# A change to a kernel

A Trainium2 kernel in raw Bass. Each change is traced through the code before it is run; then its result is given, and at the end why.

## The inputs

From the reference program:

~~~python
kernel_name = 'mk_gnn_resnorm_d1_gnn_r8_36cd62'
_drawn_inputs = setup_inputs
def setup_inputs(seed: int=0):
    np.random.seed(seed)
    _w = jnp.asarray
    def _rec_inputs():
        import jax
        import jax.numpy as jnp
        _gk = jax.random.key(seed)
        x = -0.000202 + 1 * jax.random.normal(jax.random.fold_in(_gk, 1), (12500, 128), jnp.float32)
        _s = jax.random.randint(jax.random.fold_in(_gk, 2), (100000,), 0, 12500, jnp.int32)
        _d = jax.random.randint(jax.random.fold_in(_gk, 3), (100000,), 0, 12500, jnp.int32)
        _loop = jnp.arange(12500, dtype=jnp.int32)
        src = jnp.concatenate([_s, _d, _loop])
        dst = jnp.concatenate([_d, _s, _loop])
        _o = jnp.argsort(dst, stable=True)
        src = src[_o]
        dst = dst[_o]
        edge_attr_128 = -4.21973e-05 + 0.999841 * jax.random.normal(jax.random.fold_in(_gk, 11), (212500, 128), jnp.float32)
        return (x, src, dst, edge_attr_128)
    x, src, dst, edge_attr_128 = _rec_inputs()
    def _L0_gnn_setup():
        import jax, jax.numpy as jnp
        import numpy as np
        NUM_HEADS = 8
        BN_EPS = 1e-05
        ATTN_EPS = 1e-06
        key = jax.random.key(seed)
        N, E, D = (6250, 75000, 128)
        ks = jax.random.split(key, 7)
        s = 1.0 / np.sqrt(D).astype(np.float32)
        return {'x': jax.random.normal(ks[0], (N, D), jnp.float32), 'edge_attr': jax.random.normal(ks[1], (E, D), jnp.float32), 'WQ': jax.random.normal(ks[2], (D, D), jnp.float32) * s, 'WK': jax.random.normal(ks[3], (D, D), jnp.float32) * s, 'WV': jax.random.normal(ks[4], (D, D), jnp.float32) * s, 'WE': jax.random.normal(ks[5], (D, D), jnp.float32) * s, 'bn_gamma': jnp.ones((D,), jnp.float32), 'bn_beta': jnp.zeros((D,), jnp.float32), 'edge_index': jax.random.randint(ks[6], (2, E), 0, N, dtype=jnp.int32)}
    _L0_gnn_all = _L0_gnn_setup()
    _L0_gnn_in = {k: v for k, v in _L0_gnn_all.items() if k in ('WQ', 'WK', 'WV', 'WE', 'bn_gamma', 'bn_beta')}
    del _L0_gnn_all
    return {'x': x, 'src': src, 'dst': dst, 'edge_attr_128': edge_attr_128, 'L0_gnn_WQ': _L0_gnn_in['WQ'], 'L0_gnn_WK': _L0_gnn_in['WK'], 'L0_gnn_WV': _L0_gnn_in['WV'], 'L0_gnn_WE': _L0_gnn_in['WE'], 'L0_gnn_bn_gamma': _L0_gnn_in['bn_gamma'], 'L0_gnn_bn_beta': _L0_gnn_in['bn_beta']}
def setup_inputs(seed=0):
    import zlib
    import numpy as np
    out = dict(_drawn_inputs(seed))
    spreads = {'L0_gnn_bn_gamma': (1.0, 0.2), 'L0_gnn_bn_beta': (0.0, 0.1)}
    factors = {}
    for name, (base, spread) in spreads.items():
        noise = np.random.default_rng([zlib.crc32(name.encode()), seed]).standard_normal(out[name].shape)
        drawn = base * np.exp(spread * noise) if base else spread * noise
        out[name] = jnp.asarray(drawn.astype(out[name].dtype))
    for name, factor in factors.items():
        out[name] = (out[name] * factor).astype(out[name].dtype)
    return out
~~~

## The kernel

This version passes the check below. Parts that the changes do not touch are left out, as marked.

~~~python
P = 128
HEADS = 8
TILES = 4
EG = P * TILES
WIN = 42
PARTS = 3
ROWS = WIN * PARTS
SLOTS = 16
EARS = 8
HEAD = 3
NB = 512
BLK = 480
LAG = 5
SHIFT = 8
REACH = 640
HALF = 128
FAR = -(1 << 20)
E_REAL = 212500
BN_EPS = 1e-5
ATTN_EPS = 1e-6
LN_EPS = 1e-5
def build(nc, x, xT, src, dst, first, edgeT, wq, wk, wv, we, gamma, beta, out):
# ... lines 23 to 26 left out
    ALU = mybir.AluOpType
    ACT = mybir.ActivationFunctionType
    AX = mybir.AxisListType
    ds = bass.ds
    N, D = out.shape
    NX = xT.shape[1]
    NG = edgeT.shape[0]
    NT = NG * TILES
    E = E_REAL
    DH = D // HEADS
    KV = 2 * D
    TURNS = NG // SLOTS
    LAST_TILES = -(-(E - (NG - 1) * EG) // P)
    CHUNKS = -(-N // NB)
    SWEEP = -(-N // (2 * HALF))
    NPAD = SWEEP * 2 * HALF
    LASTB = N - (TURNS - 1) * BLK
    MOST = LASTB // TILES
    ZW = BLK + REACH + WIN
    PIECE = TILES * KV
    PIECES = -(-N // PIECE)
    LOADS = [(0, 512), (512, 1024), (1024, 2048), (2048, 4096), (4096, 6144), (6144, 8192), (8192, 10240), (10240, N)]
    assert D == P and NG % SLOTS == 0 and ROWS <= P and NT == src.shape[1] and LASTB <= NB and (N - (CHUNKS - 1) * NB) % TILES == 0
    assert REACH + WIN <= 2 * BLK and NX == (TURNS + 1) * BLK and PIECES + 2 < SLOTS and LASTB % TILES == 0
    with ExitStack() as ctx:
        def sb(name, shape, dt=F32):
            return ctx.enter_context(nc.sbuf_tensor(name, shape, dt))
        def bank(name):
            return ctx.enter_context(nc.psum_tensor(name, [P, 512], F32))
        def sem(name):
            return ctx.enter_context(nc.semaphore(name))
        kv_rows = nc.dram_tensor("kv_rows", (N, KV), F32).ap()
        q_rows = nc.dram_tensor("q_rows", (NX, PARTS * D), BF16).ap()
        q_parts = q_rows.rearrange("n (k d) -> (n k) d", k=PARTS)
        z_far = nc.dram_tensor("z_far", (HEADS, N), F32).ap()
        ohT_ps = bank("ohT_ps")
        qe_ps = [bank(f"qe_ps{b}") for b in range(2)]
        eh_ps = [bank(f"eh_ps{b}") for b in range(2)]
        agg_ps = [bank(f"agg_ps{b}") for b in range(2)]
        aux_ps = bank("aux_ps")
        ohT_b = ohT_ps[:, :].bitcast(BF16)[0:ROWS, 0:EG]
        ZROWS = 3 * 32 + HEADS
        msg_ps = [agg_ps[b][:, 0:WIN] for b in range(2)]
# ... lines 70 to 73 left out
        score_ps = [qe_ps[b][:, 0:TILES * HEADS] for b in range(2)]
# ... lines 75 to 78 left out
        ring = sb("ring", [P, SLOTS * PIECE])
        kv = ring[:, :].rearrange("p (s j d) -> p s j d", s=SLOTS, j=TILES)
        ea = sb("ea", [P, EARS, EG])
        src_t = sb("src_t", [P, NT], I32)
# ... lines 83 to 85 left out
        ident = sb("ident", [P, P])
# ... lines 87 to 92 left out
        w_kv = sb("w_kv", [P, KV])
# ... lines 94 to 104 left out
        onehot_b = sb("onehot_b", [P, 4, TILES, ROWS], BF16)
        onehot = sb("onehot", [P, 8, TILES, WIN])
        kq = sb("kq", [P, TILES, D])
        ssum = sb("ssum", [P, TILES * HEADS])
        sclip = sb("sclip", [P, 2, TILES * HEADS])
        score = sb("score", [P, 2, TILES * HEADS])
        xq = sb("xq", [P, BLK])
        q_st = sb("q_st", [P, 2, TILES, PARTS, D], BF16)
        q_rest = sb("q_rest", [P, TILES, D])
        z_live = sb("z_live", [P, ZW])
        z_add = sb("z_add", [HEADS, NB])
        xs = sb("xs", [P, NB])
        z_eps = sb("z_eps", [P, TILES * HEADS])
        z_rec = sb("z_rec", [P, TILES * HEADS])
        z_wide = sb("z_wide", [P, TILES * HEADS, DH])
# ... lines 120 to 126 left out
        ZP = 80
        zeros = ea[0:ZP, 0:3, :].rearrange("p s e -> p (s e)")[:, 0:HEADS * N // ZP]
        base_i = ring[:, (SLOTS - 1) * PIECE:(SLOTS - 1) * PIECE + NG + SLOTS].bitcast(I32)
        hi_i = ring[:, (SLOTS - 2) * PIECE:(SLOTS - 2) * PIECE + NG].bitcast(I32)
        mid_i = ring[:, (SLOTS - 2) * PIECE + NG:(SLOTS - 2) * PIECE + 2 * NG].bitcast(I32)
        KVB = 12
        xT_late = ring
        y_one = ea[:, 0:4, :]
        y_sum = ea[:, 4:8, :]
        y_sq = [z_wide[:, :, :].rearrange("p q d -> p (q d)"), kq[:, :, :].rearrange("p j d -> p (j d)")]
        BANKS = len(yT_ps)
        PAIRS = TURNS // 2
        o_rows = ring[:, (SLOTS - 2) * PIECE:SLOTS * PIECE].rearrange("p (s j d) -> p s j d", s=4, j=TILES)
        ident_zero = sem("ident_zero")
        consts_made = sem("consts_made")
        consts_cast = sem("consts_cast")
        w_landed = sem("w_landed")
        wqe_landed = sem("wqe_landed")
        idx_landed = [sem(f"idx_landed{k}") for k in range(2)]
# ... lines 146 to 148 left out
        proj_ready = sem("proj_ready")
        proj_low = sem("proj_low")
        proj_high = sem("proj_high")
        kv_stored = [sem(f"kv_stored{s}") for s in range(KVB)]
# ... lines 153 to 167 left out
        q_mid = sem("q_mid")
        q_lo = sem("q_lo")
        q_stored = sem("q_stored")
        ea_landed = [sem(f"ea_landed{s}") for s in range(EARS)]
        win_landed = [sem(f"win_landed{s}") for s in range(EARS)]
        kv_landed = [sem(f"kv_landed{s}") for s in range(SLOTS)]
        onehot_done = sem("onehot_done")
        onehot_cast = sem("onehot_cast")
        ohT_ready = sem("ohT_ready")
        ohT_copied = sem("ohT_copied")
        qe_ready = sem("qe_ready")
        eh_ready = sem("eh_ready")
        kq_done = sem("kq_done")
# ... lines 181 to 185 left out
        msg_done = sem("msg_done")
# ... lines 187 to 200 left out
        st_begun = sem("st_begun")
# ... lines 202 to 216 left out
        st_stored = sem("st_stored")
        st_src, st_dst, st_safe = (sb(f"st_{k}", [P, TILES], I32) for k in ("src", "dst", "safe"))
# ... lines 219 to 226 left out
        late_landed = [sem(f"late_landed{k}") for k in range(PIECES)]
# ... lines 228 to 230 left out
        y_done = sem("y_done")
# ... lines 232 to 237 left out
        out_stored = [sem(f"out_stored{s}") for s in range(4)]
        def strays(eng, before, group_body, after):
            eng.wait_ge(stray_known, 1)
            count = eng.value_load(stray_i[0:1, 0:1], min_val=0, max_val=E)
            with eng.If(count > 0):
                before()
                with eng.Fori(0, NG) as g:
                    group_body(g)
                after()
        def group(t, u, k=0):
            return t + (u + k) // SLOTS, (u + k) % SLOTS, t * SLOTS + u + k
        def early(n, count):
            return isinstance(n, int) and n < count
        def twice(turn, s):
            return turn * (SLOTS // EARS) + s // EARS + 1
        def rows_of(table, c):
            return table[c * NB:c * NB + nodes_of(c) * TILES, :].rearrange("(p j) d -> p j d", j=TILES)
        def pieces_of(parts):
            whole = parts - parts % 16
            return [(0, whole), (whole, parts)] if parts % 16 and parts < 120 else [(0, parts)]
        def stores_into(s):
            return 16 * sum(len(pieces_of(nodes_of(c))) for c in range(s, CHUNKS, KVB))
        def load_of(c):
            end = c * NB + nodes_of(c) * TILES
            return next(k for k, (_, hi) in enumerate(LOADS) if end <= hi)
        def nodes_of(c):
            return min(P, (N - c * NB) // TILES)
        def size_of(k):
            return BLK if isinstance(k, int) and k < TURNS - 1 else LASTB
        def out_pieces(k):
            parts = size_of(k) // TILES
            return [(0, parts)] if k < TURNS - 1 else [(0, parts - parts % 16), (parts - parts % 16, parts)]
        block = ctx.enter_context(nc.Block())
        @block.sync
        def _(sp):
            for k, w in enumerate((wk, wv)):
                sp.dma_start(w_kv[:, k * D:(k + 1) * D], w).then_inc(w_landed, 16)
            for k, (lo, hi) in enumerate(LOADS):
                sp.dma_start(xT_early[:, lo:hi], xT[:, lo:hi]).then_inc(x_landed[k], 16)
                if k == 1:
                    sp.wait_ge(zeros_made, 1)
                    sp.dma_start(z_far.rearrange("h n -> (h n)").rearrange("(p c) -> p c", p=ZP), zeros).then_inc(z_zeroed, 16)
                if k == 0:
                    for to, w in ((w_q, wq), (we_sb, we)):
                        sp.dma_start(to[:, :], w).then_inc(wqe_landed, 16)
                if k == 2:
                    sp.dma_start(dst_t, dst).then_inc(ends_landed, 16)
                    sp.dma_start(first_t[:, :], first.rearrange("(a g) -> a g", a=1).to_broadcast([P, NG])).then_inc(ends_landed, 16)
            sp.dma_start(src_t[:, 0:SLOTS * TILES], src[:, 0:SLOTS * TILES]).then_inc(idx_landed[0], 16)
            sp.dma_start(src_t[:, SLOTS * TILES:NT], src[:, SLOTS * TILES:NT]).then_inc(idx_landed[1], 16)
            sp.dma_start(gam[:, :], gamma.rearrange("(d a) -> d a", a=1)).then_inc(gb_landed, 16)
            sp.dma_start(bet[:, :], beta.rearrange("(d a) -> d a", a=1)).then_inc(gb_landed, 16)
            def q_block(n0):
                return q_rows[ds(n0, BLK), :].rearrange("(p j) d -> p j d", j=TILES)
            for c in range(CHUNKS):
                s, parts = c % KVB, nodes_of(c)
                sp.wait_ge(proj_low, c + 1)
                sp.wait_ge(proj_high, c + 1)
                for lo, hi in pieces_of(parts):
                    sp.dma_start(rows_of(kv_rows, c)[lo:hi], kv[lo:hi, s, :, :]).then_inc(kv_stored[s], 16)
                if c in (4, 5):
                    sp.wait_ge(q_lo, c - 3)
                    sp.dma_start(q_block((c - 4) * BLK), q_st[0:BLK // TILES, c - 4].rearrange("p j k d -> p j (k d)")).then_inc(q_stored, 16)
            def stray_loads(g):
                sp.wait_ge(st_begun, g + 1)
                sp.dma_start(st_ea, edgeT[ds(g, 1), :, :].rearrange("a d e -> (a d) e")).then_inc(st_loaded, 16)
                for to, ends in ((st_src, src), (st_dst, dst)):
                    sp.dma_start(to[:, :], ends[:, ds(g * TILES, TILES)]).then_inc(st_loaded, 16)
            def store_far():
                sp.wait_ge(st_begun, NG + 1)
                sp.wait_ge(z_zeroed, 16)
                sp.dma_start(z_far, st_z[:, 0:N]).then_inc(st_stored, 16)
                sp.wait_ge(st_stored, 16)
            strays(sp, lambda: None, stray_loads, store_far)
            sp.wait_ge(inside_done, 1)
            def load_edges(t, u):
                _, s, n = group(t, u)
                if not early(n, EARS):
                    sp.wait_ge(eh_ready, n - EARS + 1)
                sp.dma_start(ea[:, s % EARS, :], edgeT[ds(n, 1), :, :].rearrange("a d e -> (a d) e")).then_inc(ea_landed[s % EARS], 16)
            def load_range(t, u):
                _, s, n = group(t, u)
                node = sp.value_load(first_t[0:1, ds(n, 1)], min_val=0, max_val=N - WIN)
                if not early(n, EARS):
                    sp.wait_ge(qe_ready, n - EARS + 1)
                sp.dma_start(q_win[:, s % EARS, :], q_parts[ds(node * PARTS, ROWS), :]).then_inc(win_landed[s % EARS], 16)
            def load_finished_z(t, n0, size):
                sp.wait_ge(z_turned, t)
                sp.dma_start(z_add[:, 0:size], z_far[:, ds(n0, size)]).then_inc(fin_z, 16)
            def load_finished_x(t, n0, size):
                sp.wait_ge(h_done, t)
                sp.dma_start(xs[:, 0:size], xT[:, ds(n0, size)]).then_inc(fin_x, 16)
            def edge_turn(t):
                turn = t if isinstance(t, int) else None
                for u in range(SLOTS):
                    if u == 0:
                        sp.wait_ge(q_stored, 16 * (t + 2) if turn != TURNS - 1 else 16 * (TURNS + 1))
                        if turn != TURNS - 1:
                            if turn != 0:
                                sp.wait_ge(q_ready, t + 2)
                            sp.dma_start(xq[:, :], xT[:, ds(t * BLK + 2 * BLK, BLK)]).then_inc(xq_landed, 16)
                    if u == 8 and turn != 0:
                        load_finished_x(t, t * BLK - BLK, BLK)
                        load_finished_z(t, t * BLK - BLK, BLK)
                    load_edges(t, u)
                    load_range(t, u)
                    if u == 14 and turn != TURNS - 1:
                        sp.wait_ge(q_lo, t + 3)
                        sp.dma_start(q_block(t * BLK + 2 * BLK), q_st[0:BLK // TILES, 0].rearrange("p j k d -> p j (k d)")).then_inc(q_stored, 16)
# ... lines 347 to 351 left out
            for u in range(PIECES):
                if u == 0:
                    load_finished_z(TURNS, (TURNS - 1) * BLK, LASTB)
                if u == PIECES - 1:
                    load_finished_x(TURNS, (TURNS - 1) * BLK, LASTB)
                sp.wait_ge(agg_ready, NG - SLOTS + u + 1)
                lo, hi = u * PIECE, min(N, (u + 1) * PIECE)
                sp.dma_start(xT_late[:, lo:hi], xT[:, lo:hi]).then_inc(late_landed[u], 16)
            for k in range(TURNS):
                s, size = k % 4, size_of(k)
                sp.wait_ge(o_done, k + 1)
                rows = out[k * BLK:k * BLK + size, :].rearrange("(p j) d -> p j d", j=TILES)
                for lo, hi in out_pieces(k):
                    sp.dma_start(rows[lo:hi], o_rows[lo:hi, s]).then_inc(out_stored[s], 16)
            for s in range(4):
                sp.wait_ge(out_stored[s], 16 * sum(len(out_pieces(k)) for k in range(s, TURNS, 4)))
        @block.gpsimd
        def _(pool):
            nc.gpsimd.memset(ident[:, :], 0.0).then_inc(ident_zero, 1)
            nc.gpsimd.memset(zeros, 0.0).then_inc(zeros_made, 1)
            pool.wait_ge(ident_zero, 1)
            nc.gpsimd.affine_select(out=ident[:, :], in_=ident[:, :], compare_op=ALU.not_equal, fill=1.0, base=0,
                                    pattern=[[-1, P]], channel_multiplier=1).then_inc(consts_made, 1)
            nc.gpsimd.iota(iota_i[:, :], pattern=[[1, HALF]], base=0, channel_multiplier=0).then_inc(consts_made, 1)
            nc.gpsimd.iota(base_i, pattern=[[BLK, TURNS + 1], [0, SLOTS]], base=-BLK, channel_multiplier=0).then_inc(consts_made, 1)
            def stray_gathers(g):
                pool.wait_ge(st_loaded, 48 * (g + 1))
                pool.wait_ge(st_bounded, g + 1)
                pool.sem_inc(st_gathering, 1)
                for j in range(TILES):
                    for rows, ends, to in ((kv_rows, st_src, st_kv), (x, st_safe, st_x)):
                        pool.indirect_dma_start(
                            out=to[:, j, :], out_offset=None, in_=rows,
                            in_offset=bass.IndirectOffsetOnAxis(ap=ends[:, j:j + 1], axis=0),
                        ).then_inc(st_gathered, 16)
            def strays_over():
                pool.wait_ge(st_begun, NG + 1)
                pool.wait_ge(st_stored, 16)
            for s in range(KVB):
                pool.wait_ge(kv_stored[s], stores_into(s))
            def gather(n):
                s = n % SLOTS
                if n == 0:
                    pool.wait_ge(idx_landed[0], 16)
                if n == SLOTS:
                    pool.wait_ge(idx_landed[1], 16)
                if n >= SLOTS:
                    pool.wait_ge(agg_ready, n - SLOTS + 1)
                for j in range(TILES if n < NG - 1 else LAST_TILES):
                    pool.indirect_dma_start(
                        out=kv[:, s, j, :], out_offset=None, in_=kv_rows,
                        in_offset=bass.IndirectOffsetOnAxis(ap=src_t[:, n * TILES + j:n * TILES + j + 1], axis=0),
                    ).then_inc(kv_landed[s], 16)
            for n in range(HEAD):
                gather(n)
            strays(pool, lambda: None, stray_gathers, strays_over)
            for n in range(HEAD, NG):
                gather(n)
            for k in range(TURNS):
                size = size_of(k)
                for u in range(k * BLK // PIECE, (k * BLK + size - 1) // PIECE + 1):
                    pool.wait_ge(late_landed[u], 16)
                pool.wait_ge(y1_done, k + 1)
                if k >= 4:
                    pool.wait_ge(yT_ready, k - 3)
                by_tile = y_sum[:, k % 4, 0:size].rearrange("d (j p) -> d p j", j=TILES)
                y_in, x_in = (a.rearrange("d (p j) -> d p j", j=TILES) for a in (y_one[:, k % 4, 0:size], xT_late[:, k * BLK:k * BLK + size]))
                nc.gpsimd.tensor_tensor(by_tile, y_in, x_in, ALU.add).then_inc(y_done, 1)
        @block.scalar
        def _(act):
            def highest(k, b, q, parts):
                act.wait_ge(q_ready, k + 1)
                whole = q[0:parts, :].rearrange("p (j d) -> p j d", j=TILES)
                nc.scalar.copy(q_st[0:parts, b, :, 0, :], whole).then_inc(q_hi, 1)
            def middle(k, b, rest, parts):
                act.wait_ge(q_rem, k + 1)
                nc.scalar.copy(q_st[0:parts, b, :, 1, :], rest[0:parts]).then_inc(q_mid, 1)
            QP = BLK // TILES
            for c in range(CHUNKS):
# ... lines 431 to 439 left out
                if c == 2:
                    middle(0, 0, q_rest, QP)
                    middle(1, 1, kq, QP)
            def stray_activations(g):
                act.wait_ge(st_turned, g + 1)
                nc.scalar.copy(st_xT, aux_ps[:, :]).then_inc(st_copied, 1)
                act.wait_ge(st_clip, g + 1)
                nc.scalar.activation(score[:, 0, :], sclip[:, 1, :], ACT.Exp).then_inc(st_exp, 1)
                act.wait_ge(st_added, (g + 1) * SWEEP)
            strays(act, lambda: None, stray_activations, lambda: act.wait_ge(st_begun, NG + 1))
            act.wait_ge(st_begun, 1)
            def triple(t, u, k):
                _, s, n = group(t, u, k)
                act.wait_ge(onehot_done, n + 1)
                if not early(n, 4):
                    act.wait_ge(ohT_ready, n - 3)
                thrice = onehot[:, s % 8].unsqueeze(3).to_broadcast([P, TILES, WIN, PARTS])
                nc.scalar.copy(onehot_b[:, s % 4].rearrange("p j (w k) -> p j w k", k=PARTS), thrice).then_inc(onehot_cast, 1)
            def turned(t, u, k):
                _, s, n = group(t, u, k)
                act.wait_ge(ohT_ready, n + 1)
                if not early(n, 2):
                    act.wait_ge(qe_ready, n - 1)
                nc.scalar.copy(ohT[:, s % 2, :], ohT_b).then_inc(ohT_copied, 1)
            def exponent(t, u):
                _, s, n = group(t, u)
                act.wait_ge(clip_done, n + 1)
                nc.scalar.activation(score_ps[s % 2], sclip[:, s % 2, :], ACT.Exp).then_inc(exp_done, 1)
                if not early(n, 2):
                    act.wait_ge(agg_ready, n - 1)
                nc.scalar.activation(score[:, s % 2, :], sclip[:, s % 2, :], ACT.Exp).then_inc(score_kept, 1)
            def z_shift(t, parts):
                act.wait_ge(z_turned, t + 1)
                nc.scalar.activation(z_eps[0:parts, :], zT_ps[0:parts, :], ACT.Identity, bias=eps_attn[0:parts, :]).then_inc(z_shifted, 1)
            def z_spread(t, parts):
                act.wait_ge(zr_done, t)
                wide = z_rec[0:parts, :].unsqueeze(2).to_broadcast([parts, TILES * HEADS, DH])
                nc.scalar.copy(z_wide[0:parts], wide).then_inc(zw_done, 1)
            def edge_turn(t):
                turn = t if isinstance(t, int) else None
                left = SLOTS if turn == TURNS - 1 else 2 * SLOTS
                for u in range(SLOTS):
                    exponent(t, u)
                    if u + 3 < left:
                        triple(t, u, 3)
                    if u + 2 < left:
                        turned(t, u, 2)
                    if turn != TURNS - 1:
                        if u == 2:
                            highest(t + 2, 0, aux_ps, QP)
                        if u == 4:
                            middle(t + 2, 0, q_rest, QP)
                    if turn != 0:
                        if u == 8:
                            z_shift(t, QP)
                        if u == 10:
                            z_spread(t, QP)
            for u in range(3):
                triple(0, u, 0)
            for u in range(2):
                turned(0, u, 0)
            edge_turn(0)
            with act.Fori(1, TURNS - 1) as t:
                edge_turn(t)
            edge_turn(TURNS - 1)
            z_shift(TURNS, LASTB // TILES)
            z_spread(TURNS, LASTB // TILES)
            act.wait_ge(bn_step, 1)
            nc.scalar.activation(bn[:, 2:3], bn[:, 1:2], ACT.Sqrt, bias=eps_bn[:, :]).then_inc(bn_std, 1)
            def norm_nodes(k, blocks):
                act.wait_ge(bn_step, 5)
                if k >= 4:
                    act.wait_ge(y_done, k + blocks - 4)
                size = size_of(k)
                h = acc[:, k * BLK:k * BLK + blocks * size].rearrange("d (b n) -> d b n", b=blocks)
                nc.scalar.activation(y_one[:, k % 4:k % 4 + blocks, 0:size], h, ACT.Identity, scale=bn[:, 4:5], bias=bn[:, 6:7]).then_inc(y1_done, blocks)
            def square(k):
                parts = size_of(k) // TILES
                act.wait_ge(yT_ready, k + 1)
                if k >= 2:
                    act.wait_ge(yvar_done, k - 1)
                nc.scalar.activation(y_sq[k % 2][0:parts, :], yT_ps[k % BANKS][0:parts, :], ACT.Square).then_inc(ysq_done, 1)
            def y_std(i):
                act.wait_ge(yvar_done, 2 * i + 2)
                nc.scalar.activation(ystd[0:MOST, i % 2, :], ysq[0:MOST, i % 2, :], ACT.Sqrt, bias=eps_ln[0:MOST, :], scale=1.0 / D).then_inc(ystd_done, 1)
# ... lines 525 to 537 left out
        def _(pe):
            QP = BLK // TILES
            def project_q(q, rows, size):
                for j in range(TILES):
                    last = pe.matmul(q[0:size // TILES, j * D:(j + 1) * D], rows[:, j:size:TILES], w_q[:, :], start=True, stop=True)
                last.then_inc(q_ready, 1)
# ... lines 544 to 563 left out
            def stray_products(g):
# ... lines 565 to 575 left out
                def sweep(v):
                    pe.wait_ge(st_onehots, g * SWEEP + v + 1)
                    for j in range(TILES):
                        pe.matmul(qe_ps[0][:, 0:2 * HALF], st_kv[:, j, D:KV], st_onehot[:, j, :], start=(j == 0), stop=(j == TILES - 1))
                    for j in range(TILES):
                        op = pe.matmul(qe_ps[1][0:HEADS, 0:2 * HALF], score[:, 0, j * HEADS:(j + 1) * HEADS], st_onehot[:, j, :], start=(j == 0), stop=(j == TILES - 1))
                    op.then_inc(st_summed, 1)
                with pe.Fori(0, SWEEP) as v:
                    sweep(v)
            strays(pe, lambda: None, stray_products, lambda: pe.wait_ge(st_begun, NG + 1))
            pe.wait_ge(st_begun, 1)
            pe.wait_ge(zps_clear, 4)
            pe.wait_ge(consts_cast, 1)
            pe.wait_ge(wqe_landed, 32)
            pe.sem_inc(z_turned, 1)
            def turns(t, u, k):
                _, s, n = group(t, u, k)
                pe.wait_ge(onehot_cast, n + 1)
                if not early(n, 1):
                    pe.wait_ge(ohT_copied, n)
                for j in range(TILES):
                    last = pe.transpose(ohT_b[:, j * P:(j + 1) * P], onehot_b[:, s % 4, j, :], ident_b[:, :])
                last.then_inc(ohT_ready, 1)
            def spread_q(t, u, k):
                turn, s, n = group(t, u, k)
# ... lines 601 to 607 left out
            def edge_product(t, u, k):
                turn, s, n = group(t, u, k)
                pe.wait_ge(ea_landed[s % EARS], 16 * twice(turn, s))
                if not early(n, 2):
                    pe.wait_ge(prod_done, n - 1)
                for j in range(TILES):
                    last = pe.matmul(eh_ps[s % 2][:, j * P:(j + 1) * P], ea[:, s % EARS, j * P:(j + 1) * P], we_sb[:, :], start=True, stop=True)
                last.then_inc(eh_ready, 1)
            def sum_range(t, u):
                _, s, n = group(t, u)
                pe.wait_ge(onehot_done, n + 1)
                pe.wait_ge(score_kept, n + 1)
                pe.wait_ge(msg_done, n + 1)
                if not early(n, 2):
                    pe.wait_ge(agg_added, n - 1)
                for j in range(TILES):
                    pe.matmul(msg_ps[s % 2], kv[:, s, j, D:KV], onehot[:, s % 8, j, :], start=(j == 0), stop=(j == TILES - 1))
                for j in range(TILES):
                    last = pe.matmul(z_ps[s % 2][32 * j:32 * j + HEADS, :], score[:, s % 2, j * HEADS:(j + 1) * HEADS], onehot[:, s % 8, j, :], start=True, stop=True)
                last.then_inc(agg_ready, 1)
            def turn_z(t, added, parts):
                pe.wait_ge(fin_z, 16 * t)
                pe.wait_ge(agg_added, added)
                for j in range(TILES):
                    to = zT_ps[0:parts, j * HEADS:(j + 1) * HEADS]
                    pe.matmul(to, z_live[0:ZROWS, j * parts:(j + 1) * parts], gather8[0:ZROWS, :], start=True, stop=False)
                    last = pe.matmul(to, z_add[:, j * parts:(j + 1) * parts], ident[0:HEADS, 0:HEADS], start=False, stop=True)
                last.then_inc(z_turned, 1)
            def turn_last_z(parts):
                pe.wait_ge(far_added, 1)
                pe.wait_ge(agg_added, NG)
                for j in range(TILES):
                    last = pe.matmul(zT_ps[0:parts, j * HEADS:(j + 1) * HEADS], z_live[0:ZROWS, j * parts:(j + 1) * parts], gather8[0:ZROWS, :], start=True, stop=True)
                last.then_inc(z_turned, 1)
            def turn_back(t, parts):
                pe.wait_ge(zw_done, t)
                for j in range(TILES):
                    quarter = z_wide[0:parts, j * HEADS:(j + 1) * HEADS, :].rearrange("p h d -> p (h d)")
                    last = pe.transpose(aux_ps[:, j * parts:(j + 1) * parts], quarter, ident[0:parts, 0:parts])
                last.then_inc(rT_turned, 1)
            def edge_turn(t):
                turn = t if isinstance(t, int) else None
                left = SLOTS if turn == TURNS - 1 else 2 * SLOTS
                for u in range(SLOTS):
                    if u + 2 < left:
                        turns(t, u, 2)
                    if u + 1 < left:
                        spread_q(t, u, 1)
                        edge_product(t, u, 1)
                    if u == 1 and turn != TURNS - 1:
                        pe.wait_ge(xq_landed, 16 * (t + 1))
                        project_q(aux_ps, xq, BLK)
                    if turn != 0:
                        if u == 7:
                            turn_z(t, t * SLOTS + LAG, QP)
                        if u == 12:
                            turn_back(t, QP)
                    sum_range(t, u)
# ... lines 666 to 684 left out
        def _(dve):
            QP = BLK // TILES
# ... lines 687 to 697 left out
            def remainder(k, b, q, rest, parts):
                dve.wait_ge(q_hi, k + 1)
                whole = q[0:parts, :].rearrange("p (j d) -> p j d", j=TILES)
                nc.vector.tensor_tensor(rest[0:parts], whole, q_st[0:parts, b, :, 0, :], ALU.subtract).then_inc(q_rem, 1)
            def lowest(k, b, rest, parts):
                dve.wait_ge(q_mid, k + 1)
                nc.vector.tensor_tensor(q_st[0:parts, b, :, 2, :], rest[0:parts], q_st[0:parts, b, :, 1, :], ALU.subtract).then_inc(q_lo, 1)
            def clear(c):
                hi = c * NB + nodes_of(c) * TILES if c < CHUNKS - 1 else NPAD
                nc.vector.memset(acc[:, c * NB:hi], 0.0).then_inc(acc_clear, 1)
# ... lines 708 to 753 left out
            def weigh(v_room, room, done):
                v = v_room.rearrange("p j (h d) -> p j h d", d=DH)
                wide = room.rearrange("p (j h) -> p j h", j=TILES).unsqueeze(3).to_broadcast([P, TILES, HEADS, DH])
                nc.vector.tensor_tensor(v, v, wide, ALU.mult).then_inc(done, 1)
            def stray_clear():
                for s in range(KVB):
                    dve.wait_ge(kv_stored[s], stores_into(s))
                nc.vector.memset(st_z, 0.0).then_inc(st_cleared, 1)
                dve.wait_ge(st_cleared, 1)
            def stray_sums(g):
                STEPS = 8
# ... lines 765 to 786 left out
                KEYS = 2 * (SWEEP + 1)
# ... lines 788 to 791 left out
                def sweep(v):
# ... lines 793 to 805 left out
                    for key in (st_key, st_key_hi):
                        nc.vector.tensor_scalar(key[:, :], key[:, :], -2.0 * HALF, None, ALU.add).then_inc(st_keyed, 1)
                with dve.Fori(0, SWEEP) as v:
                    sweep(v)
                dve.wait_ge(st_keyed, (g + 1) * (KEYS + 1))
                dve.sem_inc(st_begun, 1)
            dve.sem_inc(st_begun, 1)
            strays(dve, stray_clear, stray_sums, lambda: None)
            dve.sem_inc(h_done, 1)
            def one_hot(t, u, k, b):
                _, s, n = group(t, u, k)
                if not early(n, 8):
                    dve.wait_ge(agg_ready, n - 7)
                    dve.wait_ge(onehot_cast, n - 7)
                places = places_ps[b].unsqueeze(1).to_broadcast([P, TILES, WIN])
                rel = rel_t[:, ds(n * TILES, TILES)].unsqueeze(2).to_broadcast([P, TILES, WIN])
                nc.vector.tensor_tensor(onehot[:, s % 8], places, rel, ALU.is_equal).then_inc(onehot_done, 1)
            def range_of(t, u, k):
                _, _, n = group(t, u, k)
                return dve.value_load(first_t[0:1, ds(n, 1)], min_val=0, max_val=N - WIN)
# ... lines 826 to 846 left out
            def z_reciprocal(t, parts):
                dve.wait_ge(z_shifted, t)
                nc.vector.reciprocal(z_rec[0:parts, :], z_eps[0:parts, :]).then_inc(zr_done, 1)
            def attend(t, n0, size):
                dve.wait_ge(rT_turned, t)
                m = acc[:, ds(n0, size)]
                nc.vector.tensor_tensor(m, m, aux_ps[:, 0:size], ALU.mult).then_inc(att_done, 1)
            def add_x(t, n0, size):
                dve.wait_ge(fin_x, 16 * t)
                dve.wait_ge(att_done, t)
                h = acc[:, ds(n0, size)]
                nc.vector.tensor_tensor(h, h, xs[:, 0:size], ALU.add).then_inc(h_done, 1)
            def measure(t, n0, size):
                dve.wait_ge(h_done, t + 1)
                nc.vector.bn_stats(hstat[:, ds(t - 1, 1), :].rearrange("p a s -> p (a s)"), acc[:, ds(n0, size)]).then_inc(hstat_done, 1)
            def edge_turn(t):
                turn = t if isinstance(t, int) else None
                left = SLOTS if turn == TURNS - 1 else 2 * SLOTS
                for u in range(SLOTS):
                    go, s, n = group(t, u)
                    b = s % 2
                    tiles = TILES * go + (LAST_TILES if isinstance(n, int) and n == NG - 1 else TILES)
                    dve.wait_ge(kv_landed[s], 16 * tiles)
                    dve.wait_ge(qe_ready, n + 1)
                    qe = qe_ps[b][:, :].rearrange("p (j d) -> p j d", j=TILES)
                    nc.vector.tensor_tensor(kq[:, :, :], kv[:, s, :, 0:D], qe, ALU.mult).then_inc(kq_done, 1)
                    if not early(n, 2):
                        node = range_of(t, u, -2)
                    dve.wait_ge(eh_ready, n + 1)
                    dve.wait_ge(kq_done, n + 1)
                    eh = eh_ps[b][:, :].rearrange("p (j d) -> p j d", j=TILES)
                    nc.vector.tensor_tensor(kq[:, :, :], kq[:, :, :], eh, ALU.mult).then_inc(prod_done, 1)
                    dve.wait_ge(prod_done, n + 1)
                    by_head = kq[:, :, :].rearrange("p j (h d) -> p (j h) d", d=DH)
                    nc.vector.tensor_reduce(ssum[:, :], by_head, AX.X, ALU.add).then_inc(ssum_done, 1)
                    dve.wait_ge(ssum_done, n + 1)
                    nc.vector.tensor_scalar(sclip[:, b, :], ssum[:, :], -5.0, 5.0, ALU.max, ALU.min).then_inc(clip_done, 1)
                    if not early(n, 2):
                        add_range(t, u, -2, node)
                    if u + 3 < left:
                        one_hot(t, u, 3, b)
                    dve.wait_ge(exp_done, n + 1)
                    weigh(kv[:, s, :, D:KV], score_ps[b], msg_done)
                    if turn != TURNS - 1:
                        if u == 3:
                            remainder(t + 2, 0, aux_ps, q_rest, QP)
                        if u == 5:
                            lowest(t + 2, 0, q_rest, QP)
                    if u == SHIFT + 1:
                        move_z(t)
                    if turn != 0:
                        if u == 9:
                            z_reciprocal(t, QP)
                        if u == 13:
                            attend(t, t * BLK - BLK, BLK)
                        if u == 14:
                            add_x(t, t * BLK - BLK, BLK)
                        if u == 15:
                            measure(t, t * BLK - BLK, BLK)
                    if u == 14 and turn == TURNS - 1:
                        dve.wait_ge(fin_z, 16 * TURNS)
                        dve.wait_ge(agg_added, n - 1)
                        nc.vector.tensor_tensor(z_live[0:HEADS, 0:LASTB], z_live[0:HEADS, 0:LASTB], z_add[:, 0:LASTB], ALU.add).then_inc(far_added, 1)
            dve.wait_ge(z_moved, 1)
            for u in range(3):
                one_hot(0, u, 0, 0)
            edge_turn(0)
            with dve.Fori(1, TURNS - 1) as t:
                edge_turn(t)
            edge_turn(TURNS - 1)
            for u in (SLOTS - 2, SLOTS - 1):
                add_range(TURNS - 1, u, 0, range_of(TURNS - 1, u, 0))
            dve.wait_ge(agg_added, NG)
            z_reciprocal(TURNS, LASTB // TILES)
            attend(TURNS, (TURNS - 1) * BLK, LASTB)
# ... lines 922 to 934 left out
            def y_variance(k):
                i, half, parts = k // 2, k % 2 * TILES, size_of(k) // TILES
                dve.wait_ge(ysq_done, k + 1)
                nc.vector.tensor_reduce(ysq[0:parts, i % 2, half:half + TILES], y_sq[k % 2][0:parts, :].rearrange("p (j d) -> p j d", j=TILES), AX.X, ALU.add).then_inc(yvar_done, 1)
            def y_reciprocal(i):
                dve.wait_ge(ystd_done, i + 1)
                nc.vector.reciprocal(yrec[0:MOST, i % 2, :], ystd[0:MOST, i % 2, :]).then_inc(yrec_done, 1)
            def normalise(k):
                i, half, s, parts = k // 2, k % 2 * TILES, k % 4, size_of(k) // TILES
                dve.wait_ge(yrec_done, i + 1)
                if k >= 4:
                    dve.wait_ge(out_stored[s], 16 * (k // 4))
                wide = yrec[0:parts, i % 2, half:half + TILES].unsqueeze(2).to_broadcast([parts, TILES, D])
                nc.vector.tensor_tensor(o_rows[0:parts, s], yT_ps[k % BANKS][0:parts, :].rearrange("p (j d) -> p j d", j=TILES), wide, ALU.mult).then_inc(o_done, 1)
# ... lines 949 to 961 left out
def kernel(**inputs):
# ... lines 963 to 966 left out
    x, src, dst, edge = (np.asarray(inputs[k]) for k in ("x", "src", "dst", "edge_attr_128"))
# ... lines 968 to 986 left out
    for name, a in laid.items():
        a = np.ascontiguousarray(a)
        arrays[f"in_{name}"] = a
        args.append(nc.dram_tensor(f"in_{name}", a.shape, mybir.dt.from_np(a.dtype), kind="ExternalInput").ap())
    args.append(nc.dram_tensor("out", x.shape, mybir.dt.from_np(x.dtype), kind="ExternalOutput").ap())
# ... lines 992 to 995 left out
~~~

## The check

Each version is built for the chip and then run in the instruction-level simulator with its race detector on. The run must end, and the outputs must be finite and agree with the reference within bounds. A version can fail by a data race, a semaphore race, a deadlock, NaN or inf, wrong values, a read of memory that it has not written, or a refusal by the build. The simulator fills memory that was never written with NaN and refuses most reads of bytes that still belong to an earlier tile. The race detector takes semaphore waits and drains, with what follows from them, as order. Queue order serves between TensorE's matmuls and transposes, except in the row-tile case below; on another engine it does not order a compute instruction's write after an earlier compute instruction's read, whatever the distance. It also counts as data races, when nothing orders them, two engines on one PSUM bank and 32-partition quadrant, reads included; two matmuls from different row tiles of one tiling mode into one bank and quadrant; and two Pool instructions in which different Q7 cores both read or both write the same 16 partitions, the cores being counted from each operand's start partition. A wait on an engine's compute instruction covers its earlier compute instructions. Most reads of SBUF or PSUM bytes last written under another tensor's name are refused, padding included.

## Change 1, to the kernel above

~~~diff
--- before.py
+++ after.py
@@ -8,6 +8,7 @@
 SLOTS = 16
 EARS = 8
 HEAD = 3
+LIFT = 10
 NB = 512
 BLK = 480
 LAG = 5
@@ -44,10 +45,11 @@
     MOST = LASTB // TILES
     ZW = BLK + REACH + WIN
     PIECE = TILES * KV
+    ROOM0 = SLOTS - LIFT
     PIECES = -(-N // PIECE)
     LOADS = [(0, 512), (512, 1024), (1024, 2048), (2048, 4096), (4096, 6144), (6144, 8192), (8192, 10240), (10240, N)]
     assert D == P and NG % SLOTS == 0 and ROWS <= P and NT == src.shape[1] and LASTB <= NB and (N - (CHUNKS - 1) * NB) % TILES == 0
-    assert REACH + WIN <= 2 * BLK and NX == (TURNS + 1) * BLK and PIECES + 2 < SLOTS and LASTB % TILES == 0
+    assert REACH + WIN <= 2 * BLK and NX == (TURNS + 1) * BLK and PIECES + 2 < SLOTS and 0 < PIECES - LIFT < ROOM0 - 1 and LASTB % TILES == 0
     with ExitStack() as ctx:
         def sb(name, shape, dt=F32):
             return ctx.enter_context(nc.sbuf_tensor(name, shape, dt))
@@ -108,6 +110,7 @@
         ssum = sb("ssum", [P, TILES * HEADS])
         sclip = sb("sclip", [P, 2, TILES * HEADS])
         score = sb("score", [P, 2, TILES * HEADS])
+        raw = sb("raw", [P, LIFT, EG])
         xq = sb("xq", [P, BLK])
         q_st = sb("q_st", [P, 2, TILES, PARTS, D], BF16)
         q_rest = sb("q_rest", [P, TILES, D])
@@ -130,13 +133,17 @@
         hi_i = ring[:, (SLOTS - 2) * PIECE:(SLOTS - 2) * PIECE + NG].bitcast(I32)
         mid_i = ring[:, (SLOTS - 2) * PIECE + NG:(SLOTS - 2) * PIECE + 2 * NG].bitcast(I32)
         KVB = 12
-        xT_late = ring
+        lift_x = [xs[:, :], z_wide[:, :, :].rearrange("p q d -> p (q d)")]
+        lift_t = [ohT_ps, aux_ps]
+        lift_ps = [qe_ps, eh_ps]
+        x_low = ring[:, ROOM0 * PIECE:SLOTS * PIECE]
+        x_high = ring[:, 0:(PIECES - LIFT) * PIECE]
         y_one = ea[:, 0:4, :]
         y_sum = ea[:, 4:8, :]
         y_sq = [z_wide[:, :, :].rearrange("p q d -> p (q d)"), kq[:, :, :].rearrange("p j d -> p (j d)")]
         BANKS = len(yT_ps)
         PAIRS = TURNS // 2
-        o_rows = ring[:, (SLOTS - 2) * PIECE:SLOTS * PIECE].rearrange("p (s j d) -> p s j d", s=4, j=TILES)
+        o_rows = ring[:, (ROOM0 - 2) * PIECE:ROOM0 * PIECE].rearrange("p (s j d) -> p s j d", s=4, j=TILES)
         ident_zero = sem("ident_zero")
         consts_made = sem("consts_made")
         consts_cast = sem("consts_cast")
@@ -171,6 +178,8 @@
         ea_landed = [sem(f"ea_landed{s}") for s in range(EARS)]
         win_landed = [sem(f"win_landed{s}") for s in range(EARS)]
         kv_landed = [sem(f"kv_landed{s}") for s in range(SLOTS)]
+        lift_turned = sem("lift_turned")
+        lift_copied = sem("lift_copied")
         onehot_done = sem("onehot_done")
         onehot_cast = sem("onehot_cast")
         ohT_ready = sem("ohT_ready")
@@ -246,6 +255,11 @@
                 after()
         def group(t, u, k=0):
             return t + (u + k) // SLOTS, (u + k) % SLOTS, t * SLOTS + u + k
+        def room_of(s):
+            return (s + ROOM0) % SLOTS
+        def late(lo, hi):
+            cut = LIFT * PIECE
+            return x_low[:, lo:hi] if hi <= cut else x_high[:, lo - cut:hi - cut]
         def early(n, count):
             return isinstance(n, int) and n < count
         def twice(turn, s):
@@ -270,6 +284,7 @@
         block = ctx.enter_context(nc.Block())
         @block.sync
         def _(sp):
+            sp.dma_start(src_t[:, 0:LIFT * TILES], src[:, 0:LIFT * TILES]).then_inc(idx_landed[0], 16)
             for k, w in enumerate((wk, wv)):
                 sp.dma_start(w_kv[:, k * D:(k + 1) * D], w).then_inc(w_landed, 16)
             for k, (lo, hi) in enumerate(LOADS):
@@ -283,8 +298,7 @@
                 if k == 2:
                     sp.dma_start(dst_t, dst).then_inc(ends_landed, 16)
                     sp.dma_start(first_t[:, :], first.rearrange("(a g) -> a g", a=1).to_broadcast([P, NG])).then_inc(ends_landed, 16)
-            sp.dma_start(src_t[:, 0:SLOTS * TILES], src[:, 0:SLOTS * TILES]).then_inc(idx_landed[0], 16)
-            sp.dma_start(src_t[:, SLOTS * TILES:NT], src[:, SLOTS * TILES:NT]).then_inc(idx_landed[1], 16)
+            sp.dma_start(src_t[:, LIFT * TILES:NT], src[:, LIFT * TILES:NT]).then_inc(idx_landed[1], 16)
             sp.dma_start(gam[:, :], gamma.rearrange("(d a) -> d a", a=1)).then_inc(gb_landed, 16)
             sp.dma_start(bet[:, :], beta.rearrange("(d a) -> d a", a=1)).then_inc(gb_landed, 16)
             def q_block(n0):
@@ -356,7 +370,7 @@
                     load_finished_x(TURNS, (TURNS - 1) * BLK, LASTB)
                 sp.wait_ge(agg_ready, NG - SLOTS + u + 1)
                 lo, hi = u * PIECE, min(N, (u + 1) * PIECE)
-                sp.dma_start(xT_late[:, lo:hi], xT[:, lo:hi]).then_inc(late_landed[u], 16)
+                sp.dma_start(late(lo, hi), xT[:, lo:hi]).then_inc(late_landed[u], 16)
             for k in range(TURNS):
                 s, size = k % 4, size_of(k)
                 sp.wait_ge(o_done, k + 1)
@@ -387,13 +401,18 @@
             def strays_over():
                 pool.wait_ge(st_begun, NG + 1)
                 pool.wait_ge(st_stored, 16)
+            pool.wait_ge(idx_landed[0], 16)
+            for n in range(LIFT):
+                for j in range(TILES):
+                    pool.indirect_dma_start(
+                        out=raw[:, n, j * D:(j + 1) * D], out_offset=None, in_=x,
+                        in_offset=bass.IndirectOffsetOnAxis(ap=src_t[:, n * TILES + j:n * TILES + j + 1], axis=0),
+                    ).then_inc(kv_landed[room_of(n)], 16)
             for s in range(KVB):
                 pool.wait_ge(kv_stored[s], stores_into(s))
             def gather(n):
-                s = n % SLOTS
-                if n == 0:
-                    pool.wait_ge(idx_landed[0], 16)
-                if n == SLOTS:
+                s = room_of(n % SLOTS)
+                if n == LIFT:
                     pool.wait_ge(idx_landed[1], 16)
                 if n >= SLOTS:
                     pool.wait_ge(agg_ready, n - SLOTS + 1)
@@ -402,10 +421,10 @@
                         out=kv[:, s, j, :], out_offset=None, in_=kv_rows,
                         in_offset=bass.IndirectOffsetOnAxis(ap=src_t[:, n * TILES + j:n * TILES + j + 1], axis=0),
                     ).then_inc(kv_landed[s], 16)
-            for n in range(HEAD):
+            for n in range(LIFT, LIFT + HEAD):
                 gather(n)
             strays(pool, lambda: None, stray_gathers, strays_over)
-            for n in range(HEAD, NG):
+            for n in range(LIFT + HEAD, NG):
                 gather(n)
             for k in range(TURNS):
                 size = size_of(k)
@@ -415,8 +434,12 @@
                 if k >= 4:
                     pool.wait_ge(yT_ready, k - 3)
                 by_tile = y_sum[:, k % 4, 0:size].rearrange("d (j p) -> d p j", j=TILES)
-                y_in, x_in = (a.rearrange("d (p j) -> d p j", j=TILES) for a in (y_one[:, k % 4, 0:size], xT_late[:, k * BLK:k * BLK + size]))
-                nc.gpsimd.tensor_tensor(by_tile, y_in, x_in, ALU.add).then_inc(y_done, 1)
+                cut = min(max(LIFT * PIECE - k * BLK, 0), size)
+                for lo, hi in ((0, cut), (cut, size)):
+                    if lo < hi:
+                        y_in, x_in = (a.rearrange("d (p j) -> d p j", j=TILES) for a in (y_one[:, k % 4, lo:hi], late(k * BLK + lo, k * BLK + hi)))
+                        op = nc.gpsimd.tensor_tensor(by_tile[:, lo // TILES:hi // TILES, :], y_in, x_in, ALU.add)
+                op.then_inc(y_done, 1)
         @block.scalar
         def _(act):
             def highest(k, b, q, parts):
@@ -446,7 +469,7 @@
                 act.wait_ge(st_clip, g + 1)
                 nc.scalar.activation(score[:, 0, :], sclip[:, 1, :], ACT.Exp).then_inc(st_exp, 1)
                 act.wait_ge(st_added, (g + 1) * SWEEP)
-            strays(act, lambda: None, stray_activations, lambda: act.wait_ge(st_begun, NG + 1))
+            strays(act, lambda: None, stray_activations, lambda: act.wait_ge(st_stored, 16))
             act.wait_ge(st_begun, 1)
             def triple(t, u, k):
                 _, s, n = group(t, u, k)
@@ -494,6 +517,22 @@
                             z_shift(t, QP)
                         if u == 10:
                             z_spread(t, QP)
+            def lift_copy(g):
+                act.wait_ge(lift_turned, g + 1)
+                if g >= 2:
+                    act.wait_ge(proj_ready, 2 * (CHUNKS + g - 1))
+                nc.scalar.copy(lift_x[g % 2], lift_t[g % 2][:, :]).then_inc(lift_copied, 1)
+            def lift_keep(g):
+                act.wait_ge(proj_ready, 2 * (CHUNKS + g) + 1)
+                if room_of(g) < KVB:
+                    act.wait_ge(kv_stored[room_of(g)], stores_into(room_of(g)))
+                rows = kv[:, room_of(g), 0:2, :].rearrange("p j d -> p (j d)")
+                nc.scalar.copy(rows, lift_ps[g % 2][0][:, :]).then_inc(proj_low, 1)
+            lift_copy(0)
+            for g in range(LIFT):
+                if g + 1 < LIFT:
+                    lift_copy(g + 1)
+                lift_keep(g)
             for u in range(3):
                 triple(0, u, 0)
             for u in range(2):
@@ -588,6 +627,28 @@
             pe.wait_ge(consts_cast, 1)
             pe.wait_ge(wqe_landed, 32)
             pe.sem_inc(z_turned, 1)
+            def lift_turn(g):
+                pe.wait_ge(kv_landed[room_of(g)], 16 * TILES)
+                if g >= 2:
+                    pe.wait_ge(lift_copied, g - 1)
+                for j in range(TILES):
+                    last = pe.transpose(lift_t[g % 2][:, j * P:(j + 1) * P], raw[:, g, j * D:(j + 1) * D], ident[:, :])
+                last.then_inc(lift_turned, 1)
+            def lift_project(g):
+                pe.wait_ge(lift_copied, g + 1)
+                for half in range(2):
+                    if g >= 2:
+                        pe.wait_ge((proj_low, proj_high)[half], CHUNKS + g - 1)
+                    for j in (2 * half, 2 * half + 1):
+                        last = pe.matmul(lift_ps[g % 2][half][:, (j % 2) * KV:(j % 2 + 1) * KV], lift_x[g % 2][:, j * P:(j + 1) * P], w_kv[:, :], start=True, stop=True)
+                    last.then_inc(proj_ready, 1)
+            lift_turn(0)
+            for g in range(LIFT):
+                if g + 1 < LIFT:
+                    lift_turn(g + 1)
+                lift_project(g)
+            pe.wait_ge(proj_low, CHUNKS + LIFT)
+            pe.wait_ge(proj_high, CHUNKS + LIFT)
             def turns(t, u, k):
                 _, s, n = group(t, u, k)
                 pe.wait_ge(onehot_cast, n + 1)
@@ -621,7 +682,7 @@
                 if not early(n, 2):
                     pe.wait_ge(agg_added, n - 1)
                 for j in range(TILES):
-                    pe.matmul(msg_ps[s % 2], kv[:, s, j, D:KV], onehot[:, s % 8, j, :], start=(j == 0), stop=(j == TILES - 1))
+                    pe.matmul(msg_ps[s % 2], kv[:, room_of(s), j, D:KV], onehot[:, s % 8, j, :], start=(j == 0), stop=(j == TILES - 1))
                 for j in range(TILES):
                     last = pe.matmul(z_ps[s % 2][32 * j:32 * j + HEADS, :], score[:, s % 2, j * HEADS:(j + 1) * HEADS], onehot[:, s % 8, j, :], start=True, stop=True)
                 last.then_inc(agg_ready, 1)
@@ -810,7 +871,7 @@
                 dve.wait_ge(st_keyed, (g + 1) * (KEYS + 1))
                 dve.sem_inc(st_begun, 1)
             dve.sem_inc(st_begun, 1)
-            strays(dve, stray_clear, stray_sums, lambda: None)
+            strays(dve, stray_clear, stray_sums, lambda: dve.wait_ge(st_stored, 16))
             dve.sem_inc(h_done, 1)
             def one_hot(t, u, k, b):
                 _, s, n = group(t, u, k)
@@ -865,11 +926,16 @@
                 for u in range(SLOTS):
                     go, s, n = group(t, u)
                     b = s % 2
-                    tiles = TILES * go + (LAST_TILES if isinstance(n, int) and n == NG - 1 else TILES)
-                    dve.wait_ge(kv_landed[s], 16 * tiles)
+                    room = room_of(s)
+                    if early(n, LIFT):
+                        dve.wait_ge(proj_low, CHUNKS + n + 1)
+                        dve.wait_ge(proj_high, CHUNKS + n + 1)
+                    else:
+                        tiles = TILES * go + (LAST_TILES if isinstance(n, int) and n == NG - 1 else TILES)
+                        dve.wait_ge(kv_landed[room], 16 * tiles)
                     dve.wait_ge(qe_ready, n + 1)
                     qe = qe_ps[b][:, :].rearrange("p (j d) -> p j d", j=TILES)
-                    nc.vector.tensor_tensor(kq[:, :, :], kv[:, s, :, 0:D], qe, ALU.mult).then_inc(kq_done, 1)
+                    nc.vector.tensor_tensor(kq[:, :, :], kv[:, room, :, 0:D], qe, ALU.mult).then_inc(kq_done, 1)
                     if not early(n, 2):
                         node = range_of(t, u, -2)
                     dve.wait_ge(eh_ready, n + 1)
@@ -886,7 +952,7 @@
                     if u + 3 < left:
                         one_hot(t, u, 3, b)
                     dve.wait_ge(exp_done, n + 1)
-                    weigh(kv[:, s, :, D:KV], score_ps[b], msg_done)
+                    weigh(kv[:, room, :, D:KV], score_ps[b], msg_done)
                     if turn != TURNS - 1:
                         if u == 3:
                             remainder(t + 2, 0, aux_ps, q_rest, QP)
@@ -910,6 +976,12 @@
             dve.wait_ge(z_moved, 1)
             for u in range(3):
                 one_hot(0, u, 0, 0)
+            for g in range(LIFT):
+                dve.wait_ge(proj_ready, 2 * (CHUNKS + g) + 2)
+                if room_of(g) < KVB:
+                    dve.wait_ge(kv_stored[room_of(g)], stores_into(room_of(g)))
+                rows = kv[:, room_of(g), 2:4, :].rearrange("p j d -> p (j d)")
+                nc.vector.tensor_copy(rows, lift_ps[g % 2][1][:, :]).then_inc(proj_high, 1)
             edge_turn(0)
             with dve.Fori(1, TURNS - 1) as t:
                 edge_turn(t)
~~~

### Trace

1. Hunks in order.
   - `LIFT = 10`, `ROOM0 = 6`, and a wider assert.
   - New SBUF tensor `raw` [128, 10, 512] fp32, which is 20480 bytes per partition.
   - Views: `lift_x` (`xs`, `z_wide`), `lift_t` (`ohT_ps`, `aux_ps`), `lift_ps` (`qe_ps`, `eh_ps`), `x_low`/`x_high` in place of `xT_late`, and `o_rows` moved to ring rooms 4 and 5.
   - Semaphores `lift_turned` and `lift_copied`; helpers `room_of` and `late`.
   - SP: `src_t` is split at column 40, with the first part loaded first; late loads go through `late`.
   - Pool: ten raw gathers; `gather` uses rooms and starts at n=10; the residual add is split at 10240.
   - ACT: stray exit waits `st_stored`; `lift_copy` and `lift_keep` added.
   - PE: `lift_turn` and `lift_project` added; `sum_range` uses the room.
   - DVE: stray exit waits `st_stored`; a lift copy loop is added; `edge_turn` uses rooms and new waits.

2. Constants. NG=416, TURNS=26, LASTB=500, CHUNKS=25, PIECE=1024, PIECES=13. The assert `0 < PIECES - LIFT < ROOM0 - 1` reads 0<3<5 and holds. Many allocations are in left-out lines, so the total with 20 KiB more cannot be formed. That remains a risk, not a finding.

3. Indices and `raw`. SP loads `src_t[:, 0:40]` on `idx_landed[0]`, and Pool waits 16 before the gathers for n=0..9, which use columns 0..39. Columns 40 on land under `idx_landed[1]`, awaited at `n == LIFT`, the first `gather` call. Each raw gather fills 128 partitions × 128 columns from input `x`; four of them complete `raw[:, n, :]`. These groups hold 5120 edges, all real. Nobody else writes `raw`.

4. Do the `kv_landed` counts survive? Group 0 has room 6 and its raw gathers give 64; PE waits `16 * TILES` = 64. Group 16 (room 6) adds 64 only after `agg_ready` 1, so nothing else can meet PE's wait. DVE at turn 1 waits 16·8=128. Group 10 has room 0 with its own 64. Group 415 has room 5: 16·(100+1), matching 25 turns of four tiles plus one. The counts agree.

5. Early room writes. Could ACT or DVE overwrite ring bytes still in use? Rooms 6..11 carry projection chunks, and both `lift_keep` and the DVE loop wait `kv_stored[room_of(g)]`. Rooms 14 and 15 held `hi_i`, `mid_i` and `base_i`. Pool's old gathers 14 and 15 came after `strays`, whose first line waits `stray_known`; ACT and DVE pass that same wait before their lift writes. On the stray branch the new exits wait `st_stored` 16. SP issues that store after `st_begun` NG+1, which DVE has already given, so no cycle forms. HEAD gathers 10, 11, 12 go to rooms 0, 1, 2, the rooms they used before, after all `kv_stored` waits.

6. Lift handshake by hand.
   - PE turns g=0 into `ohT_ps`, then g=1 into `aux_ps`; project 0 waits `lift_copied` 1. ACT copies 0 after `lift_turned` 1, copies 1 after 2, then keeps 0 after `proj_ready` 51.
   - Turn 2 needs `lift_copied` 1; copy 2 needs `lift_turned` 3 and `proj_ready` 2·26=52, which is project 0 complete, so `xs` is free.
   - Project 2 needs `proj_low` and `proj_high` 26, which are the keeps of group 0.
   - At g=9: turn 9 needs `lift_copied` 8, project 9 needs 10 copies and `proj_low` and `proj_high` 33; ACT waits 69, DVE 70.
   - No cycle appears, given two `proj_ready` increments per chunk. The prologue lines that show those increments are left out.

7. Bank conflicts. For even g, `qe_ps[0]` goes to ACT and `qe_ps[1]` to DVE; for odd g, `eh_ps[0]` and `eh_ps[1]`. PE works on the other pair until both keeps are counted. ACT reads `lift_t[g % 2]` while PE writes the other bank. Each output stays within one bank, as the Trainium skill's PSUM page requires. Ends: PE waits `proj_low` and `proj_high` 35 before `turns`, and `lift_copied` 10 was passed, so all four operand banks and `ohT_ps`/`aux_ps` are free.

8. First use of these banks. Is the prologue's last read ordered before `lift_turn(0)`? PE passes `stray_known`, `st_begun`, `zps_clear` 4 and `consts_cast`. Project 0 also waits for an ACT instruction that follows all of ACT's projection copies. The bank use of the prologue, and what the DVE increments cover, are in left-out lines; no printed line shows a missing order.

9. DVE's `one_hot(0, u, 0, 0)` reads `places_ps[0]` just before the lift. Does the lift destroy it? `qe_ps` and `eh_ps` are rewritten whole every group, so values kept across groups cannot live there. The exact bank is unprinted, but the lift adds whole-bank overwrites only to `ohT_ps` and `aux_ps`, and `places_ps` is indexed by parity, as neither of those is.

10. `xs` and `z_wide` afterwards. SP's first `xs` load, at turn 1 u=8, waits `h_done` 1, which DVE gives before the lift, so that wait alone is too weak. SP has earlier waited `eh_ready` up to 16, however. PE gives those after all lift projections, and matmuls complete in order per the Trainium skill's TensorE page. `z_wide` is rewritten at turn 1 u=10 after `clip_done`, which follows `eh_ready`. Both close.

11. Arithmetic. The transpose of [edge, d] through fp32 `ident` gives [d, edge]; as the stationary operand against `w_kv` it yields K then V for each edge. Tiles 0,1 land in `kv[room, 0:2]`, tiles 2,3 in `2:4`, the gathered layout. DVE waits both counts at 25+n+1 before multiplying; PE reads V after `msg_done`. `ident` predates `consts_cast` as far as the printed names show.

12. The end. Piece u waits group 400+u, whose room is (u+6)%16. Piece 0 goes to room 6, piece 9 to room 15, piece 10 to room 0, piece 12 to room 2: 12500−10240=2260 of 3072 columns. `o_rows` takes rooms 4 and 5, those of the final groups 14 and 15. For k=21 the range 10080..10560 splits with cut 160: `x_low[10080:10240]` and `x_high[0:320]`, with `by_tile` slices 0:40 and 40:120. Both Pool instructions start at partition 0, so each core keeps its partitions, and the trailing `y_done` covers the earlier one. For k=25 cut is 0, a single instruction.

13. Weighing. The riskiest new access is the reuse of `xs` by SP at turn 1, closed by `sp.wait_ge(eh_ready, n - EARS + 1)`. The remaining doubt is SBUF room and the unprinted prologue order on the lift banks. No printed fault was found, so the forecast is that the check passes.

Verdict before the run: it passes the check (chance of passing: 73 in 100).

### Result

The version passed the check. It also gave the right result on a Trainium2 chip.

## Why change 1 passed

A near version failed with a data race:

~~~text
RaceCondition: Single-core race (core 0)
WRITE(ring) without proper synchronization with prior op READ(ring) that updates kv_stored6 to 32, but this WRITE only waited on kv_stored6 >= 16. The prior op is SDMA packets on HWDGE queue of SP (qSPDynamicHW) engines 0,1,2,3,4,5,6,7,8,9,10,11,12,13,14,15 (#39 on engine 0).
Prior Instruction I-132 :  SP DMACopy wait:S[proj_high]>=19 out=[dt.float32@kv_rows_set+2359296:[[1024, 128], [1, 1024]]] in=[dt.float32@ring_set+6144:[[16384, 128], [1, 1024]]] queue=qSPDynamicHW mode=Copy oob_is_err=True cce_op=AluOpType.bypass single_packet=False ant_dge_precooked=True  update:S[kv_stored6]+=16
[cut]
~~~

From that version to this one:

~~~diff
--- before.py
+++ after.py
@@ -470,5 +470,5 @@
                 nc.scalar.activation(score[:, 0, :], sclip[:, 1, :], ACT.Exp).then_inc(st_exp, 1)
                 act.wait_ge(st_added, (g + 1) * SWEEP)
-            strays(act, lambda: None, stray_activations, lambda: act.wait_ge(st_begun, NG + 1))
+            strays(act, lambda: None, stray_activations, lambda: act.wait_ge(st_stored, 16))
             act.wait_ge(st_begun, 1)
             def triple(t, u, k):
@@ -525,4 +525,6 @@
             def lift_keep(g):
                 act.wait_ge(proj_ready, 2 * (CHUNKS + g) + 1)
+                if room_of(g) < KVB:
+                    act.wait_ge(kv_stored[room_of(g)], stores_into(room_of(g)))
                 rows = kv[:, room_of(g), 0:2, :].rearrange("p j d -> p (j d)")
                 nc.scalar.copy(rows, lift_ps[g % 2][0][:, :]).then_inc(proj_low, 1)
@@ -870,5 +872,5 @@
                 dve.sem_inc(st_begun, 1)
             dve.sem_inc(st_begun, 1)
-            strays(dve, stray_clear, stray_sums, lambda: None)
+            strays(dve, stray_clear, stray_sums, lambda: dve.wait_ge(st_stored, 16))
             dve.sem_inc(h_done, 1)
             def one_hot(t, u, k, b):
@@ -977,4 +979,6 @@
             for g in range(LIFT):
                 dve.wait_ge(proj_ready, 2 * (CHUNKS + g) + 2)
+                if room_of(g) < KVB:
+                    dve.wait_ge(kv_stored[room_of(g)], stores_into(room_of(g)))
                 rows = kv[:, room_of(g), 2:4, :].rearrange("p j d -> p (j d)")
                 nc.vector.tensor_copy(rows, lift_ps[g % 2][1][:, :]).then_inc(proj_high, 1)
~~~

The easiest place to break is the ring room a lifted group is written into. Group 0 has `room_of(0)` = 6. Room 6 earlier staged chunks 6 and 18 (`KVB = 12`), which SP stores from the ring, so `stores_into(6)` is 32.

Before change 1 Pool filled the ring, behind `pool.wait_ge(kv_stored[s], stores_into(s))`. Now ACT and DVE fill rooms 6 to 15 for groups 0 to 9. Pool's raw gathers stand above that wait, so PE's `kv_landed` wait carries nothing about the stores. The line that keeps it right is `act.wait_ge(kv_stored[room_of(g)], stores_into(room_of(g)))`, with its DVE twin.

The near version lacks both; it also lacks the two `st_stored` waits on the stray exits, which the message does not concern. Its message gives SP's I-132 reading ring offset 6144 = 6 × 1024 and storing at 2359296 = 18 × 512 × 256, chunk 18. The later write had only seen `kv_stored6 >= 16`, chunk 6's store. The writer is not named; likely it is the group 0 copy by ACT or DVE.

The rule comes from the check and the message: an ACT or DVE write over bytes a DMA reads must be ordered after that DMA's completion, here by a wait for its full semaphore count. The Trainium skill's DMA page agrees that only the full count shows completion.

The trace in hindsight. The forecast was right. Step 5 decided it: both copies wait `kv_stored` for rooms 6 to 11.

Step 5 also says gathers 10, 11, 12 take "the rooms they used before"; before, those gathers used rooms 10, 11, 12, and rooms 0, 1, 2 belonged to groups 0, 1, 2.

Step 1's "ten raw gathers" are forty DMAs, four for each of ten groups. Step 7 says PE stays off a pair "until both keeps are counted"; `lift_project` waits for each half's count alone, `proj_low` before the first bank and `proj_high` before the second, which is enough.

Step 9 counts added whole-bank overwrites "only to `ohT_ps` and `aux_ps`", leaving aside `qe_ps` and `eh_ps`, which every group rewrites; in all the lift overwrites six banks whole: those two, both `qe_ps` and both `eh_ps`.

Step 9's view of `places_ps` was a guess. Steps 2, 6 and 8 left allocations, the prologue's `proj_ready` count and its bank use open. The pass settles space, the count and order on the run path; the reported chip result settles the values there. Whether the stray branch ran is not printed.

To carry over. When a buffer's writer moves from one engine to others, check that each new writer waits for the full count of every DMA store still reading that slot, since the old writer's wait no longer stands in its chain.
